# A change to a kernel

A Trainium2 kernel in raw Bass. Each change is traced through the code before it is run; then its result is given, and at the end why.

## The inputs

From the reference program:

~~~python
kernel_name = 'mk_flamingo_gated_d4_seqx_r8_97fbf6'
~~~

The reference program's inputs, by name, type and shape:

~~~text
x: float32 [2, 512, 128]
ctx_1024: float32 [2, 77, 128]
mask_1x1xSxS2_bk1: bool [1, 1, 512, 77]
mask_BxSx1_ik1: int32 [2, 512, 1]
g_xattn: float32 [4]
g_ffn: float32 [4]
L0_xattn_Wq: float32 [128, 128]
L0_xattn_Wk: float32 [128, 128]
L0_xattn_Wv: float32 [128, 128]
L0_xattn_Wp: float32 [128, 128]
L0_xattn_bp: float32 [128]
L0_xattn_lq1: float32 [4]
L0_xattn_lk1: float32 [4]
L0_xattn_lq2: float32 [4]
L0_xattn_lk2: float32 [4]
L0_xattn_subln_w: float32 [8]
L0_ffn_router_w: float32 [128, 8]
L0_ffn_w1: float32 [8, 128, 512]
L0_ffn_w2: float32 [8, 512, 128]
L1_xattn_Wq: float32 [128, 128]
L1_xattn_bq: float32 [128]
L1_xattn_Wk: float32 [128, 128]
L1_xattn_bk: float32 [128]
L1_xattn_Wv: float32 [128, 128]
L1_xattn_bv: float32 [128]
L1_xattn_Wo: float32 [128, 128]
L1_xattn_bo: float32 [128]
L1_ffn_W_r: float32 [128, 128]
L1_ffn_W_k: float32 [128, 128]
L1_ffn_W_v: float32 [128, 128]
L1_ffn_mu_r: float32 [128]
L1_ffn_mu_k: float32 [128]
L2_xattn_Wq: float32 [128, 128]
L2_xattn_bq: float32 [128]
L2_xattn_Wk: float32 [128, 128]
L2_xattn_bk: float32 [128]
L2_xattn_Wv: float32 [128, 128]
L2_xattn_bv: float32 [128]
L2_xattn_Wo: float32 [128, 128]
L2_xattn_bo: float32 [128]
L2_ffn_router_w: float32 [8, 128]
L2_ffn_router_bias: float32 [8]
L2_ffn_sw1: float32 [128, 256]
L2_ffn_sw3: float32 [128, 256]
L2_ffn_sw2: float32 [256, 128]
L2_ffn_ew1: float32 [8, 128, 128]
L2_ffn_ew2: float32 [8, 128, 128]
L3_xattn_Wq: float32 [128, 128]
L3_xattn_bq: float32 [128]
L3_xattn_Wk: float32 [128, 128]
L3_xattn_bk: float32 [128]
L3_xattn_Wv: float32 [128, 128]
L3_xattn_bv: float32 [128]
L3_xattn_Wo: float32 [128, 128]
L3_xattn_bo: float32 [128]
L3_ffn_mosa_router_w: float32 [128, 8]
L3_ffn_mosa_wqkv: float32 [128, 8, 192]
L3_ffn_mosa_wo: float32 [512, 128]
L3_ffn_dense_wqkv: float32 [128, 8, 192]
L3_ffn_dense_wo: float32 [512, 128]
~~~

## The kernel

This version passes the check below. Parts that the changes do not touch are left out, as marked.

~~~python
from contextlib import ExitStack
import numpy as np
import concourse.bass as bass
from concourse import mybir
F32 = mybir.dt.float32
I32 = mybir.dt.int32
U8 = mybir.dt.uint8
BF16 = mybir.dt.bfloat16
ALU = mybir.AluOpType
ACT = mybir.ActivationFunctionType
AX = mybir.AxisListType
D = 128
B = 2
T = 512
N = B * T
NT = N // 128
TB = T // 128
SK = 77
E = 8
CAP = N // E
F = 512
EPS = 1e-5
BIG = 3.0e38
NEG = -1.0e30
LAMBDA_INIT = 0.8 - 0.6 * float(np.exp(-0.3 * 4))
ATTN = [dict(layer=0, nsub=4, nh=8, scale=0.5),
        dict(layer=2, nsub=2, nh=8, scale=8 ** -0.5),
        dict(layer=3, nsub=2, nh=4, scale=128 ** -0.5)]
for _c in ATTN:
# ... lines 30 to 36 stand in the diff
HEAD0 = ((0, 3), (3, 3), (6, 2))
WIDE0 = 32 * NG
def first_bank(u, half):
    return 3 if (u, half) == (0, 1) else 0
def chunk0(g, c):
    return (c * CUT, min(CUT, GK - c * CUT))
PREFETCHED = (1, 5, 7)
# ... lines 44 to 51 left out
ROT = 32
# ... lines 53 to 58 left out
def tiles_done(n):
    r, i = divmod(n, len(TURNS))
# ... lines 61 to 67 left out
    at = 2 * (RING.index((kind, n)) % 2)
# ... lines 69 to 110 left out
def before(a, name):
    return sum(signals(c)[name] for c in ATTN[1:a])
def columns(*widths):
    at, out = 0, {}
# ... lines 115 to 144 left out
    put("slot0", np.tile(CAP * np.arange(8.0), (128, 8)))
# ... lines 146 to 181 left out
    at = np.arange(T)
# ... lines 183 to 194 left out
def build(nc, A, out):
    with ExitStack() as ctx:
        sems = {}
        def S(name):
            if name not in sems:
                sems[name] = ctx.enter_context(nc.semaphore(name))
            return sems[name]
        def sb(name, shape, dt=F32):
            return ctx.enter_context(nc.sbuf_tensor(name, shape, dt))
        PS = ctx.enter_context(nc.psum_tensor("PS", [128, 8, 512], F32))
# ... lines 205 to 209 left out
        ctxr = sb("ctxr", [128, B, 8 * SK])
        ctxf = ctxr[:].rearrange("p b k -> p (b k)")
        wa = sb("wa", [128, 4, 4, 128])
        wa0, wa1, wa2, wa3 = (wa[:, n] for n in range(4))
# ... lines 214 to 231 left out
        def C(name, p=128):
            lo, hi = CONST[name]
            return cst[0:p, lo:hi]
# ... lines 235 to 243 left out
        ident = C("ident")
# ... lines 245 to 259 left out
        WIDE = [None] + [keys[:, 1024 + 512 * n:1536 + 512 * n].rearrange("p (n f) -> p n f", n=2) for n in range(2)]
# ... lines 261 to 269 left out
        VA = [va8, va8, sb("va16", [128, B, 2, 3, 68])]
# ... lines 271 to 274 left out
        PT = sb("PT", [128, 4, T])
# ... lines 276 to 293 left out
        r8t = sb("r8t", [128, 10, 8])
        ein = PT[:, 2:4].rearrange("p a t -> p (a t)")
# ... lines 296 to 298 left out
        hparts = [htokf.bitcast(BF16)[:, 0:1024], htokf.bitcast(BF16)[:, 1024:2048], den[:, 0].bitcast(BF16)]
        eparts = [eo[:].rearrange("p z f -> p (z f)").bitcast(BF16)[:, 0:256], eo[:].rearrange("p z f -> p (z f)").bitcast(BF16)[:, 256:512],
                  den[:, 3].bitcast(BF16)[:, 0:256]]
        left_h = [den[:, 1 + b] for b in range(B)]
        left_e = [den[:, 3, 256 + 128 * z:384 + 128 * z] for z in range(2)]
        destb = sq[:].rearrange("p b t -> p (b t)")
        gateb = xc[:].rearrange("p b t -> p (b t)")
# ... lines 306 to 309 left out
        rt = sb("rt", [128, 10, 64])
        QK = [wmoe[:, r * 2 * T:(r + 1) * 2 * T].rearrange("p (j t) -> p j t", j=2) for r in range(2)]
        PR = [wmoe[:, (2 + r) * 2 * T:(3 + r) * 2 * T].rearrange("p (z t) -> p z t", z=2) for r in range(2)]
        PTR = [PTB[:, 2 * r:2 * r + 2] for r in range(2)]
        SW = [den[:, 2 * r:2 * r + 2] for r in range(2)]
# ... lines 315 to 330 left out
        spz = [rt[:, 0:8, :].rearrange("p (q a) c -> p q (a c)", q=4),
# ... lines 332 to 341 left out
        head = CONST["tri"][0]
        PART = {"first": ("const", 0, head), "const": ("const", head, CONST["_"]),
                "x0": ("xT", 0, T), "x1": ("xT", T, N)}
        loads = [[("first", cst[:, 0:head]), ("x0", xb[0])],
                 [("x1", xb[1])],
                 [("wa0", wa0), ("ctx", ctxr[:, :, 0:GK]), ("cols", cols[:])],
                 [("const", cst[:, head:])],
                 [("ctx8", ctxr[:, :, GK:]), ("rw0", rw0[:]), ("w1", wmoe[:, 0:E * F]), ("w2", wmoe[:, E * F:2 * E * F])],
# ... lines 350 to 357 stand in the diff
        @block.sync
        def _(sp):
            for n, group in enumerate(loads):
                if n == lot["wm"]:
                    sp.wait_ge(S("x_ready"), 2 * 6)
                if n == lot["ew1"]:
# ... lines 364 to 404 left out
        class Chain:
            def __init__(self, eng, name):
                self.eng, self.name, self.n = eng, name, 0
            def __call__(self, ins):
                self.n += 1
                ins.then_inc(S(self.name), 1)
                self.eng.wait_ge(S(self.name), self.n)
        @block.tensor
        def _(pe):
            def mm(o, l, r, start=True, stop=True):
                return nc.tensor.matmul(o, l, r, start=start, stop=stop, skip_group_check=True)
            def keep_clock(bank, *widths):
                for w in widths:
                    mm(PS[:, bank, 0:w], ident, cst[:, 0:w])
            def ln_centre(i, b):
                if i > 0:
                    pe.wait_ge(S("x_ready"), 2 * i + b - 1)
                else:
                    arrived(pe, *(("first", "x0") if b == 0 else ("x1",)))
                mm(PS[:, centre_bank(i, b), :], C("center"), xb[b]).then_inc(S("ln_centered"), 1)
            def ln_variance(i, b):
                pe.wait_ge(S("ln_act"), 2 * (2 * i + b) + 1)
                for t in range(TB):
                    last = mm(PS[:, spread_bank(i, b), t:t + 1], sq[:, b, t * 128:(t + 1) * 128], C("mean"))
                last.then_inc(S("ln_var"), 1)
            def ln_spread(i, b):
                pe.wait_ge(S("ln_rstd"), 2 * i + b + 1)
                for t in range(TB):
                    last = nc.tensor.transpose(PS[:, spread_bank(i, b), t * 128:(t + 1) * 128],
                                               rstd[:, b, t:t + 1].to_broadcast([128, 128]), ident)
                last.then_inc(S("ln_bcast"), 1)
            def layernorm(i):
                for part in (ln_centre, ln_variance, ln_spread):
                    if part is ln_spread:
                        pe.wait_ge(S("ln_act"), 4 * i + 2)
# ... lines 440 to 461 stand in the diff
                    mm(PS[0:WIDE0, bank, :], wqk0[:, 0, s * WIDE0:(s + 1) * WIDE0], h[u // 4]).then_inc(S("l0_query"), 1)
                def scores(u, half):
                    pe.wait_ge(S("l0_q_placed"), u + 1)
                    at = first_bank(u, half)
                    if u == 1 and half == 0:
                        pe.wait_ge(S("l0_max"), 1)
                    elif u:
                        pe.wait_ge(S("l0_max"), 2 * u + half)
                    b, s = divmod(u, 4)
# ... lines 471 to 476 left out
                def turn_max(u):
                    pe.wait_ge(S("l0_max"), 2 * u + 2)
                    for t in range(TB):
                        last = nc.tensor.transpose(PS[0:WIDE0, 7, t * 128:(t + 1) * 128], mxn[:, t, :], ident)
                    last.then_inc(S("l0_max_turned"), 1)
                def turned_scores(u, c):
                    b, s = divmod(u, 4)
                    for g in range(NG):
                        rows, (c0, m) = slice(32 * g, 32 * g + 32), chunk0(g, c)
                        if u or c:
                            pe.wait_ge(S("l0_exps"), 6 * u + 3 * c + g - 2)
                        mm(PS[0:m, 3 + g, :], KA0[rows, b, s, c0:c0 + m], QA0[rows, u, :]).then_inc(S("l0_turned_scores"), 1)
# ... lines 489 to 519 left out
                for b in range(B):
                    for c in range(2):
                        c0, m = chunk0(0, c)
# ... lines 523 to 593 left out
            def attention(a, i, w):
                c = ATTN[a]
                nsub, nh = c["nsub"], c["nh"]
                chunks = c["chunks"]
# ... lines 598 to 625 left out
                def turn_keys(u, *js):
                    if u == 0 and js[0] == 0:
                        pe.wait_ge(s_("q_placed"), before(a, "q_placed") + nsub * B)
                    for j in js:
# ... lines 630 to 632 left out
                        elif j == 2 and u == 3:
                            pe.wait_ge(s_("y_placed"), before(a, "y_placed") + 1)
                    turned = lambda j, t: nc.tensor.transpose(
                        PS[0:chunks[j][1], TURNED_BANK[a][j], t * 128:(t + 1) * 128],
                        WQS[u % 2][:, t, chunks[j][0]:chunks[j][0] + chunks[j][1]], ident)
                    first = 3 if a == 1 else 2
                    done = before(a, "exps") + (TB if a == 1 else 2) * u
                    pe.wait_ge(s_("exps"), done + (3 if a == 1 else 1))
# ... lines 641 to 643 left out
                    pe.wait_ge(s_("exps"), done + (4 if a == 1 else 2))
# ... lines 645 to 648 left out
                def weigh(u, j):
# ... lines 650 to 653 left out
                    if j == 0 and u > 0:
                        pe.wait_ge(s_("o_taken"), before(a, "o_taken") + u)
# ... lines 656 to 661 left out
                def turn(b):
                    pe.wait_ge(s_("o_taken"), before(a, "o_taken") + nsub * (b + 1))
                    if b == 1:
                        pe.wait_ge(s_("y_placed"), before(a, "y_placed") + 1)
# ... lines 666 to 668 left out
                    last.then_inc(s_("turned"), 1)
                def project(b):
                    pe.wait_ge(s_("att_done"), before(a, "att_done") + b + 1)
# ... lines 672 to 686 left out
                for u in range(len(units)):
# ... lines 688 to 707 left out
                    if units[u][1] == nsub - 1:
# ... lines 709 to 718 left out
                pe.wait_ge(s_("y_placed"), before(a, "y_placed") + B)
            def moe():
                arrived(pe, "rw0")
                for b in range(B):
                    if b == 0:
                        ln_centre(1, 1)
                    else:
                        ln_variance(1, 1)
                        keep_clock(2, 512)
                        ln_spread(1, 1)
                        keep_clock(2, 512)
                    pe.wait_ge(S("ln_h"), 2 + b + 1)
                    for t in range(TB):
                        n = b * TB + t
# ... lines 733 to 765 stand in the diff
                pe.wait_ge(S("moe_bcopied"), 4)
                def up(e):
                    if e >= 2:
                        pe.wait_ge(S("moe_gelu"), e - 1)
                    for f in range(4):
                        last = mm(PS[:, 4 + e % 2, f * 128:(f + 1) * 128], w1[:, e, f * 128:(f + 1) * 128],
                                  ein[:, e * CAP:(e + 1) * CAP])
# ... lines 773 to 781 left out
                def combine(e):
                    pe.wait_ge(S("moe_GT"), e + 1)
                    for n, part in enumerate(eparts):
# ... lines 785 to 892 left out
            def final_layer():
# ... lines 894 to 907 left out
                def values(n, bank):
# ... lines 909 to 916 left out
                def scores(n):
# ... lines 918 to 924 left out
                    at, to = ring_banks("turn", n).start, 0
# ... lines 926 to 1116 left out
        def _(act):
            A_ = nc.scalar.activation
# ... lines 1119 to 1128 left out
            def context(a, kbias, kfunc, obias):
                nsub = ATTN[a]["nsub"]
                s_ = lambda n: S("at_" + n)
                act.wait_ge(s_("keys"), before(a, "keys") + 1)
                act.wait_ge(S("bias_padded"), 16 * 4)
                A_(small[:, 11 + a:12 + a], PS[:, KBANK[a], 400:401], ACT.Identity, bias=V(obias))
                for s in range(nsub):
                    src = PS[:, KBANK[a], s * 154:s * 154 + 154]
                    dst = (kT if a == 1 else KA3)[:, s, :]
                    last = A_(dst, src, kfunc, bias=bias(kbias, s))
                last.then_inc(s_("k_placed"), 1)
            def attention(a, i, qbias):
                c = ATTN[a]
                nsub = c["nsub"]
                s_ = lambda n: S("at_" + n)
                layernorm(i)
                for b in range(B):
                    for s in range(nsub):
                        act.wait_ge(s_("query"), before(a, "query") + nsub * b + s + 1)
# ... lines 1148 to 1150 left out
                chunks = c["chunks"]
                def project(b):
                    act.wait_ge(s_("projected"), before(a, "projected") + b + 1)
                    A_(yb[:, b, :], PS[:, 7, :], ACT.Identity, bias=small[:, 11 + a:12 + a]).then_inc(s_("y_placed"), 1)
# ... lines 1155 to 1159 left out
                def weights(u, t):
                    act.wait_ge(s_("pool_diffs"), TB * u + t + 1)
                    tile = WQS[u % 2][:, t, :]
                    A_(tile, tile, ACT.Exp, scale=c["scale"]).then_inc(s_("exps"), 1)
                def half_weights(u, half):
                    act.wait_ge(s_("diffs"), 2 * u + half + 1)
                    tiles = WQS[u % 2][:, 2 * half:2 * half + 2, 0:c["rows"]]
                    A_(tiles, tiles, ACT.Exp, scale=c["scale"]).then_inc(s_("exps"), 1)
                def copy(u, j):
                    m = chunks[j][1]
                    act.wait_ge(s_("turned_keys"), before(a, "turned_keys") + u * len(chunks) + j + 1)
                    nc.scalar.copy(WK[a][j][0:m, :], PS[0:m, TURNED_BANK[a][j], :]).then_inc(s_("by_act"), 1)
# ... lines 1172 to 1204 left out
            def attention0():
                def place(u, bank):
                    act.wait_ge(S("l0_query"), u + 1)
                    nc.scalar.copy(QA0[:, u, :], PS[0:WIDE0, bank, :]).then_inc(S("l0_q_placed"), 1)
                def weights(u, c):
                    for g in range(NG):
                        m = chunk0(g, c)[1]
                        act.wait_ge(S("l0_turned_scores"), 6 * u + 3 * c + g + 1)
                        A_(P0[3 * c + g][0:m, :], PS[0:m, 3 + g, :], ACT.Exp, scale=0.5).then_inc(S("l0_exps"), 1)
                def root(b):
                    act.wait_ge(S("l0_rms_eps"), b + 1)
                    A_(rmsr[:, b, :, :], rms[:, b, :].rearrange("p (t n) -> p t n", t=TB), ACT.Sqrt).then_inc(S("l0_rms_r"), 1)
                def project(b):
                    act.wait_ge(S("l0_projected"), b + 1)
                    A_(yb[:, b, :], PS[:, 7, :], ACT.Identity, bias=V("bp")).then_inc(S("l0_y_placed"), 1)
# ... lines 1220 to 1222 left out
                def sums(u):
                    act.wait_ge(S("l0_weighed"), u + 1)
                    nc.scalar.copy(oT, PS[0:WIDE0, 6, :]).then_inc(S("l0_o_placed"), 1)
# ... lines 1226 to 1240 left out
            def moe():
                ln_squares(1, 1)
                for b in range(B):
                    act.wait_ge(S("moe_logits"), b + 1)
                    nc.scalar.copy(hparts[0][:, b * T:(b + 1) * T], PS[:, 4 + b, :])
                    nc.scalar.copy(left_h[b], PS[:, 4 + b, :]).then_inc(S("moe_htok"), 1)
# ... lines 1247 to 1259 stand in the diff
                        act.wait_ge(S("moe_down"), e - 1)
                    A_(hid[:, e % 2, :], PS[:, 4 + e % 2, :], ACT.Gelu_apprx_tanh).then_inc(S("moe_gelu"), 1)
            def linear():
                layernorm(2)
                for b in range(B):
                    act.wait_ge(S("lin_num"), b + 1)
                    nc.scalar.copy(yb[:, b, :], PS[:, 2 * b, :]).then_inc(S("lin_numc"), 1)
                for b in range(B):
                    act.wait_ge(S("lin_proj"), b + 1)
                    act.wait_ge(S("lin_att"), b + 1)
                    A_(yb[:, b, :], PS[:, 6 + b, :], ACT.Identity, bias=V("bo1")).then_inc(S("lin_y"), 1)
            def rwkv():
                layernorm(3)
                for b in range(B):
                    act.wait_ge(S("ln_h"), 2 * 3 + b + 1)
                    for mu, dst in ((0, xc), (1, sq)):
                        A_(dst[:, b, :], hp[:, b, 0:T], ACT.Identity, scale=small[:, 6 + mu:7 + mu]).then_inc(S("mix_previous"), 1)
                for b in range(B):
                    act.wait_ge(S("mix_up"), 2 * b + 1)
                    A_(yb[:, b, :], PS[:, 4 + 2 * b, :], ACT.Sigmoid).then_inc(S("mix_act"), 1)
                    act.wait_ge(S("mix_up"), 2 * b + 2)
                    A_(PTB[:, b, :], PS[:, 5 + 2 * b, :], ACT.Relu).then_inc(S("mix_act"), 1)
            def experts():
                ln_squares(5, 1)
                act.wait_ge(S("ex_logits"), 1)
                A_(rt[:, 0, :], PS[:, 6, 0:64], ACT.Sigmoid).then_inc(S("ex_sig"), 1)
# ... lines 1286 to 1293 left out
            def final_layer():
# ... lines 1295 to 1302 left out
                def router(b):
                    act.wait_ge(S("sp_router"), b + 1)
                    nc.scalar.copy(wk[32 * b:32 * b + 8, :], PS[0:8, (7, 5)[b], :]).then_inc(S("sp_work"), 1)
# ... lines 1306 to 1308 left out
                def values(n, k, bank):
                    act.wait_ge(S("d_values"), k + 1)
                    nc.scalar.copy(VD[n], PS[:, bank, :]).then_inc(S("d_v_placed"), 1)
                def exps(n):
                    r, i = divmod(n, 3)
                    to = 0
# ... lines 1315 to 1326 left out
                def turned(n):
                    act.wait_ge(S("d_groups"), n + 1)
                    if n >= 2:
                        act.wait_ge(S("d_weighed"), 2 * (n - 1))
                    width = 128 * sum(t + 1 for t in TURNS[n % 3])
                    nc.scalar.copy(PTR[n % 2][:, :, 0:width], PS[:, 4:6, 0:width]).then_inc(S("d_turned"), 1)
                def take(r):
                    b, q = divmod(r, 4)
                    act.wait_ge(S("d_weighed"), 6 * (r + 1))
                    nc.scalar.copy(AVT[:, b, q, :], PS[:, 6, :]).then_inc(S("d_taken"), 1)
                def sparse(b, s):
                    if s == "angles":
                        act.wait_ge(S("sp_product"), made(b, s))
                        nc.scalar.copy(placed[b], PS[0:PLACED, 7, :]).then_inc(S("sp_taken"), 1)
                    elif s in ("gather", "q", "k", "v", "weights", "sums"):
                        to = {"gather": xg[b], "q": sqk[:, 0, :], "k": sqk[:, 1, :], "v": spv[:, 0, :],
                              "weights": spv[:, 1, :], "sums": spo}[s]
                        act.wait_ge(S("sp_product"), made(b, s))
                        nc.scalar.copy(to, PS[:, 7, :]).then_inc(S("sp_taken"), 1)
                    elif s == "slots":
                        act.wait_ge(S("sp_taken"), made(b, s))
                        A_(sps[:, 0, :], slot[:, 8:16], ACT.Exp, scale=-1.0).then_inc(S("sp_exps"), 1)
                    elif s == "scores":
                        act.wait_ge(S("sp_diff"), 1)
                        A_(spp, sdiff, ACT.Exp, scale=HP ** -0.5).then_inc(S("sp_exps"), 1)
# ... lines 1352 to 1358 left out
                def widened(r):
# ... lines 1360 to 1362 left out
                    nc.scalar.copy(wide.rearrange("p (t z w) -> p t z w", t=TB, z=2),
                                   recd[:].unsqueeze(3).to_broadcast([128, TB, 2, 64])).then_inc(S("d_wide"), 1)
# ... lines 1365 to 1391 left out
                nc.scalar.copy(sdiff, PS[:, 7, :]).then_inc(S("d_taken"), 1)
            arrived(act, "cols")
            A_(tg[:], V("g"), ACT.Tanh).then_inc(S("gates"), 1)
            act.wait_ge(S("lam_dots"), 2)
            A_(small[:, 2:4], small[:, 0:2], ACT.Exp).then_inc(S("gates"), 1)
# ... lines 1397 to 1405 left out
        def _(dve):
# ... lines 1407 to 1418 left out
                    for b in range(B):
                        part(i, b)
            def widen(dst, src, width):
                n = src.shape[2]
                return v.tensor_copy(dst.rearrange("p (t n w) -> p t n w", t=TB, n=n),
                                     src.unsqueeze(3).to_broadcast([128, TB, n, width]))
# ... lines 1425 to 1447 stand in the diff
                nsub, nh = c["nsub"], c["nh"]
                chunks = c["chunks"]
                s_ = lambda n: S("at_" + n)
                layernorm(i)
                units = [(b, s) for b in range(B) for s in range(nsub)]
                def masked(u, t):
# ... lines 1454 to 1457 left out
                    v.tensor_tensor(tile.rearrange("p (g i k) -> p g i k", g=4, k=SK),
                                    PS[:, 0:4, t % 2 * 154:t % 2 * 154 + 154].rearrange("p g (i k) -> p g i k", k=SK),
                                    mbias[:, t, :].unsqueeze(1).unsqueeze(1).to_broadcast([128, 4, 2, SK]),
# ... lines 1461 to 1464 left out
                    link(v.tensor_reduce(m, tile.rearrange("p (h k) -> p h k", k=SK), AX.X, ALU.max))
                    v.tensor_scalar(m, m, 0.5 * NEG, None, ALU.max).then_inc(s_("max_taken"), 1)
                def differences(u):
                    m = mx[:].rearrange("p z n -> p (z n)").rearrange("p (g t) -> p g t", t=TB)
                    src = PS[:, 0:4, 0:TB * SK].rearrange("p g (t k) -> p g t k", k=SK)
                    dve.wait_ge(s_("scores"), before(a, "scores") + u + 1)
                    link(v.tensor_reduce(m, src, AX.X, ALU.max))
                    if u > 1:
                        dve.wait_ge(s_("turned_keys"), before(a, "turned_keys") + len(chunks) * (u - 1))
                    for half in range(2):
                        tiles = slice(2 * half, 2 * half + 2)
                        v.tensor_tensor(WQS[u % 2][:, tiles, 0:c["rows"]].rearrange("p t (g k) -> p t g k", k=SK),
                                        src[:, :, tiles].rearrange("p g t k -> p t g k"),
                                        m[:, :, tiles].rearrange("p g t -> p t g").unsqueeze(3).to_broadcast([128, 2, 4, SK]),
                                        ALU.subtract).then_inc(s_("diffs"), 1)
                def take(u):
                    b, s = units[u]
                    dve.wait_ge(s_("weighed"), before(a, "weighed") + u + 1)
# ... lines 1483 to 1489 left out
                def place(b):
                    dve.wait_ge(s_("turned"), before(a, "turned") + b + 1)
                    v.tensor_copy(att[:, b, :], PS[:, 7, :]).then_inc(s_("att_done"), 1)
                def add(b):
                    dve.wait_ge(s_("y_placed"), before(a, "y_placed") + b + 1)
# ... lines 1495 to 1501 left out
                def copy(u, j):
                    m = chunks[j][1]
                    dve.wait_ge(s_("turned_keys"), before(a, "turned_keys") + u * len(chunks) + j + 1)
                    v.tensor_copy(WK[a][j][0:m, :], PS[0:m, TURNED_BANK[a][j], :]).then_inc(s_("by_dve"), 1)
# ... lines 1506 to 1533 left out
            def attention0():
# ... lines 1535 to 1542 left out
                def values():
                    dve.wait_ge(S("pool_set"), POOL_SET["first"])
                    vm = C("vmask0", CUT).rearrange("p (c f) -> p c f", c=2)
# ... lines 1546 to 1585 left out
                def mean_squares(b):
# ... lines 1587 to 1592 left out
                    v.reciprocal(rms[:, b, :], rms[:, b, :]).then_inc(S("l0_rms_eps"), 1)
# ... lines 1594 to 1632 left out
                        scale(0)
                    elif u == 7:
                        add(0)
                take(NU - 1)
                mean_squares(1)
                ln_eps(1, 0)
                scale(1)
# ... lines 1640 to 1685 stand in the diff
                dve.wait_ge(S("pool_set"), POOL_SET["iota"])
# ... lines 1687 to 1702 stand in the diff
                        dve.wait_ge(S("moe_combined"), e - 1)
                    v.tensor_scalar(GB[:, e % 2, :], destb[:], C("slotid")[:, e:e + 1], None,
                                    ALU.is_equal).then_inc(S("moe_GT"), 1)
                    dve.wait_ge(S("moe_down"), e + 1)
                    hi, mid, lo = (part[:, e % 2 * 128:e % 2 * 128 + 128] for part in eparts)
                    out_, left = PS[:, 6 + e % 2, 0:128], left_e[e % 2]
                    v.tensor_copy(hi, out_).then_inc(S("moe_eo"), 1)
                    dve.wait_ge(S("moe_eo"), 3 * e + 1)
                    link(v.tensor_tensor(left, out_, hi, ALU.subtract))
                    v.tensor_copy(mid, left).then_inc(S("moe_eo"), 1)
                    dve.wait_ge(S("moe_eo"), 3 * e + 2)
                    v.tensor_tensor(lo, left, mid, ALU.subtract).then_inc(S("moe_eo"), 1)
                dve.wait_ge(S("moe_combined"), E)
                for b in range(B):
                    link(v.tensor_tensor(yb[:, b, :], gateb[:, b * T:(b + 1) * T], PS[:, 2 + b, :], ALU.mult))
                    residual(b, 4)
            def linear():
# ... lines 1720 to 1728 left out
                v.tensor_tensor(ksh[:], PS[:, 5, 256:288].rearrange("p (b f) -> p b f", b=B),
                                C("head8").unsqueeze(1).to_broadcast([128, B, 16]), ALU.mult).then_inc(S("lin_features"), 1)
# ... lines 1731 to 1734 left out
                for b in range(B):
# ... lines 1736 to 1738 left out
                    widen(xc[:, b, :], rmsr[:, b, :, :], 8).then_inc(S("lin_rec"), 1)
# ... lines 1740 to 1761 left out
            def experts():
                ln_eps(5, 1)
                ln_scale(5, 1)
                def routing():
# ... lines 1766 to 1782 left out
                    v.tensor_tensor(rt[:, 9, :], rt[:, 4, :], rt[:, 2, :], ALU.add).then_inc(S("ex_comb"), 1)
# ... lines 1784 to 1808 left out
            def final_layer():
                v.memset(wk, 0.0).then_inc(S("sp_marks"), 1)
                def maxima(n):
# ... lines 1812 to 1822 left out
                    to = 0
# ... lines 1824 to 1827 left out
                def rope_queries():
                    first = QK[0][:, 0, :]
# ... lines 1830 to 1874 left out
                def sparse(b, s):
                    def product():
                        dve.wait_ge(S("sp_product"), made(b, s))
                    if s == "columns":
# ... lines 1879 to 1884 left out
                        for t in range(1, TB):
                            ins = v.tensor_tensor(selT[:, 1, t * 16:t * 16 + 16], selT[:, 1, t * 16 - 16:t * 16],
# ... lines 1887 to 1890 left out
                    elif s == "turns":
                        product()
                        for c in range(B):
                            for j in range(2):
                                ins = v.tensor_copy(trig[64 * c:64 * c + ROT, j, :], PS[64 * c + ROT * j:64 * c + ROT * j + ROT, 7, :])
# ... lines 1896 to 1913 left out
                    elif s in ("out0", "out1"):
                        a = int(s[-1])
                        product()
                        for c in range(B):
                            for z in range(2):
                                ins = v.tensor_tensor(
# ... lines 1920 to 1967 left out
            for n in range(2):
                to = wqk0[:, n].rearrange("p (s g r) -> p s g r", s=4, g=NG)
                of = wa0[:, n].rearrange("p (s r) -> p s r", s=4)
                v.tensor_copy(to[:, :, 0:2, 0:12], of[:, :, 0:24].rearrange("p s (g r) -> p s g r", g=2)).then_inc(S("l0_widened"), 1)
                v.tensor_copy(to[:, :, 2, 0:8], of[:, :, 24:32]).then_inc(S("l0_widened"), 1)
            arrived(dve, "cols", "first")
            link(v.tensor_tensor(small[:, 8:12], V("lq1"), V("lk1"), ALU.mult))
            v.tensor_reduce(small[:, 0:1], small[:, 8:12], AX.X, ALU.add).then_inc(S("lam_dots"), 1)
            dve.wait_ge(S("lam_dots"), 1)
            link(v.tensor_tensor(small[:, 8:12], V("lq2"), V("lk2"), ALU.mult))
            v.tensor_reduce(small[:, 1:2], small[:, 8:12], AX.X, ALU.add).then_inc(S("lam_dots"), 1)
# ... lines 1979 to 1996 left out
        def _(pool):
# ... lines 1998 to 2002 left out
            def widen(a):
                arrived(pool, f"wa{ATTN[a]['layer']}")
                pool.wait_ge(S("wide_cleared"), 1)
                for n in range(2):
                    to = WIDE[a][:, n, :].rearrange("p (r w) -> p r w", w=32)
                    last = g.tensor_copy(to[:, :, 0:16], wa[:, a + 1, n, :].rearrange("p (r w) -> p r w", w=16))
                last.then_inc(S("at_wide"), 1)
            def build(b):
                if b == 0:
                    pool.wait_ge(S("at_k_placed"), 1)
                for s in range(ATTN[1]["nsub"]):
                    g.tensor_tensor(KA[1][:, b, s, :].rearrange("p (i k) -> p i k", k=SK),
                                    kT[:, s, b * SK:(b + 1) * SK].unsqueeze(1).to_broadcast([128, 2, SK]),
                                    C("kmaskp").unsqueeze(2).to_broadcast([128, 2, SK]), ALU.mult).then_inc(S("at_k_built"), 1)
            def differences():
                for u in range(B * ATTN[1]["nsub"]):
                    for t in range(TB):
                        tile = WQS[u % 2][:, t, :].rearrange("p (n k) -> p n k", k=SK)
                        pool.wait_ge(S("at_max_taken"), TB * u + t + 1)
                        g.tensor_tensor(tile, tile, mx[:, t % 2, :].unsqueeze(2).to_broadcast([128, 8, SK]),
                                        ALU.subtract).then_inc(S("at_pool_diffs"), 1)
            def final_layer():
                layernorm(7)
                def first_keys():
                    keys_, turned = QK[0][:, 1, :], SW[0][:, 1, :]
# ... lines 2028 to 2031 left out
                    g.tensor_tensor(keys_, keys_, turned, ALU.add).then_inc(S("d_roped"), 1)
                def rope(r):
                    qk, turned = QK[r % 2], SW[r % 2]
                    table = lambda name: C3(name).unsqueeze(1).to_broadcast([128, 2, T])
                    pool.wait_ge(S(f"d_moved_{r % 2}"), 64 * ((r + r % 2) // 2))
                    g.tensor_tensor(turned, turned, table("ropes"), ALU.mult).then_inc(S("d_roped"), 1)
                    g.tensor_tensor(qk, qk, table("ropec"), ALU.mult).then_inc(S("d_roped"), 1)
                    pool.wait_ge(S("d_roped"), 3 * r + 1)
                    g.tensor_tensor(qk, qk, turned, ALU.add).then_inc(S("d_roped"), 1)
                pool.wait_ge(S("pool_set"), POOL_SET["last"])
                first_keys()
                def sparse_rope():
                    turned = trig[:, 2:4]
# ... lines 2045 to 2047 left out
                    g.tensor_tensor(turned, turned, table(1), ALU.mult).then_inc(S("sp_roped"), 1)
                    g.tensor_tensor(sqk, sqk, table(0), ALU.mult).then_inc(S("sp_roped"), 1)
                    pool.wait_ge(S("sp_roped"), 2)
                    g.tensor_tensor(sqk, sqk, turned, ALU.add).then_inc(S("sp_roped"), 1)
# ... lines 2052 to 2061 left out
            arrived(pool, "first")
            for b in range(B):
                for z in range(2):
                    g.tensor_copy(VA0[:, b, z, :, :, 24:27],
                                  C("vone0", CUT).rearrange("p (g c i) -> p g c i", g=NG, c=2)).then_inc(S("pool_set"), 1)
# ... lines 2067 to 2069 left out
            arrived(pool, "const")
            for a, one, nh in ((0, "vone8", 8), (2, "vone16", 4)):
                for b in range(B):
                    for z in range(2):
                        last = g.tensor_copy(VA[a][:, b, z, :, 64:64 + nh], C(one).rearrange("p (c n) -> p c n", n=nh))
                        last.then_inc(S("pool_set"), 1)
            layernorm(1)
# ... lines 2077 to 2085 stand in the diff
            g.tensor_copy(mask3f[:], mask3).then_inc(S("pool_set"), 1)
            layernorm(2)
            layernorm(3)
            pool.wait_ge(S("x_ready"), 2 * 4)
            layernorm(4)
            differences()
            layernorm(5)
# ... lines 2093 to 2103 left out
def layout(i):
    f = np.float32
    A = {}
    A["xT"] = i["x"].reshape(N, D).T
# ... lines 2108 to 2169 left out
~~~

## The check

Each version is built for the chip and then run in the instruction-level simulator with its race detector on. The run must end, and the outputs must be finite and agree with the reference within bounds. A version can fail by a data race, a semaphore race, a deadlock, NaN or inf, wrong values, a read of memory that it has not written, or a refusal by the build. The simulator fills memory that was never written with NaN and refuses most reads of bytes that still belong to an earlier tile.

## Change 1, to the kernel above

~~~diff
--- before.py
+++ after.py
@@ -30,7 +30,8 @@
     _c["rows"] = _c["nh"] * SK
     _c["chunks"] = [(c, min(128, _c["rows"] - c)) for c in range(0, _c["rows"], 128)]
 KBANK = [4, 7, 6]
-VBANK = [(6, 6), (2, 4), (2, 3)]
+VBANK = [(6, 6), (2, 4), (3, 5)]
+VFIRST = [0, 0, 1]
 NG = 3
 GK = 3 * SK
 CUT = 116
@@ -350,8 +351,8 @@
                  [("rows", rows[:]), ("wa1", wa1), ("wf1", wf1[:])],
                  [("wa2", wa2), ("maskq", maskq[:]),
                   ("mask3", mask3)],
+                 [("wa3", wa3)],
                  [("sw13", sw13[:]), ("sw2", sw2[:]), ("ew1", wlate[:, 0:1024]), ("ew2", wlate[:, 1024:2048])],
-                 [("wa3", wa3)],
                  [("const3", cst3[:]), ("wd", wd[:]), ("wod", wod[:]), ("wom", wom[0:64]), ("wom", wom[64:128])],
                  [("wm", wm[:])]]
         lot = {name: n for n, group in enumerate(loads) for name, _ in group}
@@ -440,22 +441,22 @@
                         keep_clock(centre_bank(i, 0), 512, 256)
                     for b in range(B):
                         part(i, b)
-            def context(a, w, vbias):
+            def context_keys(a, w, vbias):
                 c = ATTN[a]
-                nsub, chunks = c["nsub"], c["chunks"]
                 s_ = lambda n: S("at_" + n)
                 arrived(pe, f"wa{c['layer']}", "ctx8")
                 pe.wait_ge(s_("wide"), a)
-                for s in range(nsub):
+                for s in range(c["nsub"]):
                     last = mm(PS[:, KBANK[a], s * 154:s * 154 + 154], WIDE[a][:, 1, s * 128:(s + 1) * 128], ctxr[:, :, 0:SK])
                 if vbias:
                     last = mm(PS[:, KBANK[a], 400:401], w[:, 3, :], V(vbias))
                 last.then_inc(s_("keys"), 1)
-                for b in range(B):
-                    for j, (c0, m) in enumerate(chunks):
-                        o = PS[0:m, VBANK[a][b] + j // 4, (j % 4) * 128:(j % 4) * 128 + 128]
-                        last = mm(o, ctxr[:, b, c0:c0 + m], w[:, 2, :])
-                    last.then_inc(s_("values"), 1)
+            def context_values(a, w, b):
+                for j, (c0, m) in enumerate(ATTN[a]["chunks"]):
+                    k = VFIRST[a] + j
+                    o = PS[0:m, VBANK[a][b] + k // 4, (k % 4) * 128:(k % 4) * 128 + 128]
+                    last = mm(o, ctxr[:, b, c0:c0 + m], w[:, 2, :])
+                last.then_inc(S("at_values"), 1)
             def attention0():
                 def query(u, bank):
                     s = u % 4
@@ -733,33 +734,37 @@
                         nc.tensor.transpose(PS[:, 4 + b, t * 128:(t + 1) * 128], h[b][:, t * 128:(t + 1) * 128], ident)
                         last = mm(PS[:, 6, n * 8:n * 8 + 8], h[b][:, t * 128:(t + 1) * 128], rw0[:, 0:8])
                     last.then_inc(S("moe_logits"), 1)
+                context_keys(1, wa2, "bv2")
                 pe.wait_ge(S("moe_htok"), 2)
-                context(1, wa2, "bv2")
-                pe.wait_ge(S("at_k_placed"), 1)
-                keep_clock(0, 512)
+                context_values(1, wa2, 0)
                 pe.wait_ge(S("moe_choice"), 2)
-                mm(PS[:, 7, 0:64], C("tri"), rt[:, 3, :], stop=False)
-                mm(PS[:, 7, 0:64], C("ones"), rt[:, 4, :], start=False).then_inc(S("moe_cum"), 1)
-                keep_clock(0, 512, 512)
+                mm(PS[:, 0, 0:64], C("tri"), rt[:, 3, :], stop=False)
+                for t in range(1, NT):
+                    last = mm(PS[:, 0, 8 * t:64], C("ones"), rt[:, 3, 0:64 - 8 * t], start=False, stop=(t == NT - 1))
+                last.then_inc(S("moe_cum"), 1)
+                context_values(1, wa2, 1)
+                context_keys(2, wa3, "bv3")
+                for b in range(B):
+                    context_values(2, wa3, b)
+                def turned(row):
+                    for t in range(NT):
+                        last = nc.tensor.transpose(PS[:, 6 + t // 4, (t % 4) * 128:(t % 4) * 128 + 128],
+                                                   r8t[:, row, t:t + 1].to_broadcast([128, 128]), ident)
+                    last.then_inc(S("moe_slots"), 1)
+                pe.wait_ge(S("at_k_placed"), 2)
+                pe.wait_ge(S("moe_choice"), 3)
+                turned(6)
                 for t in range(NT):
                     pe.wait_ge(S("moe_G"), t + 1)
-                    pe.wait_ge(S("moe_parts"), t // TB + 1)
+                    pe.wait_ge(S("moe_parts"), (1, 4)[t // TB])
                     for n, part in enumerate(hparts):
                         for k in range(2):
                             last = mm(PS[:, k, :], part[:, t * 128:(t + 1) * 128], GB[:, t % 2, k * 512:(k + 1) * 512],
                                       start=(t == 0 and n == 0), stop=(t == NT - 1 and n == 2))
                     last.then_inc(S("moe_gathered"), 1)
-                pe.wait_ge(S("at_v_placed"), 2)
-                context(2, wa3, "bv3")
-                pe.wait_ge(S("at_k_placed"), 2)
-                for t in range(NT):
-                    last = nc.tensor.transpose(PS[:, 4 + t // 4, (t % 4) * 128:(t % 4) * 128 + 128],
-                                               r8t[:, 5, t:t + 1].to_broadcast([128, 128]), ident)
-                last.then_inc(S("moe_slots"), 1)
-                for t in range(NT):
-                    last = nc.tensor.transpose(PS[:, 6 + t // 4, (t % 4) * 128:(t % 4) * 128 + 128],
-                                               r8t[:, 6, t:t + 1].to_broadcast([128, 128]), ident)
-                last.then_inc(S("moe_slots"), 1)
+                    if t == 1:
+                        pe.wait_ge(S("moe_bcopied"), 2)
+                        turned(5)
                 arrived(pe, "w1", "w2")
                 pe.wait_ge(S("at_v_placed"), 4)
                 pe.wait_ge(S("moe_ein"), 2)
@@ -1247,13 +1252,16 @@
                 act.wait_ge(S("moe_choice"), 1)
                 A_(rt[:, 2, :], rt[:, 1, :], ACT.Exp).then_inc(S("moe_exp"), 1)
                 context(1, "bk2", ACT.Identity, "bo2")
+                act.wait_ge(S("moe_parts"), 2)
+                nc.scalar.copy(hparts[1][:, T:N], left_h[1]).then_inc(S("moe_parts"), 1)
                 context(2, "bk3", ACT.Tanh, "bo3")
-                act.wait_ge(S("moe_slots"), 1)
-                for k in range(2):
-                    nc.scalar.copy(destb[:, k * 512:(k + 1) * 512], PS[:, 4 + k, :]).then_inc(S("moe_bcopied"), 1)
-                act.wait_ge(S("moe_slots"), 2)
-                for k in range(2):
-                    nc.scalar.copy(gateb[:, k * 512:(k + 1) * 512], PS[:, 6 + k, :]).then_inc(S("moe_bcopied"), 1)
+                for n, to in enumerate((gateb, destb)):
+                    act.wait_ge(S("moe_slots"), n + 1)
+                    for k in range(2):
+                        nc.scalar.copy(to[:, k * 512:(k + 1) * 512], PS[:, 6 + k, :]).then_inc(S("moe_bcopied"), 1)
+                A_(r8t[:, 9, :], r8t[:, 6, :], ACT.Gelu_apprx_tanh)
+                act.wait_ge(S("moe_gathered"), NT)
+                nc.scalar.copy(ein[:, 512:1024], PS[:, 1, :]).then_inc(S("moe_ein"), 1)
                 for e in range(E):
                     act.wait_ge(S("moe_up"), e + 1)
                     if e >= 2:
@@ -1425,23 +1433,22 @@
             def residual(b, gate):
                 v.scalar_tensor_tensor(xb[b], yb[:, b, :], tg[:, gate:gate + 1], xb[b], ALU.mult,
                                        ALU.add).then_inc(S("x_ready"), 1)
-            def context(a):
+            def place_values(a, b, z):
                 c = ATTN[a]
                 nh, chunks = c["nh"], c["chunks"]
                 s_ = lambda n: S("at_" + n)
                 vm = C("vmask8" if nh == 8 else "vmask16").rearrange("p (c f) -> p c f", f=64)
                 full = [j for j, (_, m) in enumerate(chunks) if m == 128]
-                for b in range(B):
-                    dve.wait_ge(s_("values"), before(a, "values") + b + 1)
-                    for z in range(2):
-                        n = len(full)
-                        v.tensor_tensor(VA[a][:, b, z, 0:n, 0:64],
-                                        PS[:, VBANK[a][b], 0:n * 128].rearrange("p (c f) -> p c f", f=128)[:, :, z * 64:z * 64 + 64],
-                                        vm[:, 0:n, :], ALU.mult)
-                        m = chunks[-1][1]
-                        at = (n % 4) * 128 + z * 64
-                        last = v.tensor_tensor(VA[a][0:m, b, z, n, 0:64], PS[0:m, VBANK[a][b] + n // 4, at:at + 64], vm[0:m, n, :],
-                                               ALU.mult)
+                n, first = len(full), VFIRST[a] * 128
+                dve.wait_ge(s_("values"), before(a, "values") + b + 1)
+                v.tensor_tensor(VA[a][:, b, z, 0:n, 0:64],
+                                PS[:, VBANK[a][b], first:first + n * 128].rearrange("p (c f) -> p c f", f=128)[:, :, z * 64:z * 64 + 64],
+                                vm[:, 0:n, :], ALU.mult)
+                m = chunks[-1][1]
+                at = (VFIRST[a] + n) % 4 * 128 + z * 64
+                last = v.tensor_tensor(VA[a][0:m, b, z, n, 0:64], PS[0:m, VBANK[a][b] + (VFIRST[a] + n) // 4, at:at + 64], vm[0:m, n, :],
+                                       ALU.mult)
+                if z == 1:
                     last.then_inc(s_("v_placed"), 1)
             def attention(a, i, layer):
                 c = ATTN[a]
@@ -1640,46 +1647,47 @@
                 ln_scale(1, 0)
                 place(1)
                 add(1)
-            def first_max(vals, out_, tmp, m):
+            def first_max(vals, out_, tmp, m, done=None):
                 v3 = lambda t: t.rearrange("p (t e) -> p t e", e=8)
                 link(v.tensor_reduce(m, v3(vals), AX.X, ALU.max))
                 link(v.tensor_tensor(v3(tmp), v3(vals), m.unsqueeze(2).to_broadcast([128, 8, 8]), ALU.is_equal))
                 link(v.tensor_tensor(tmp, tmp, C("firstw"), ALU.mult))
                 link(v.tensor_reduce(m, v3(tmp), AX.X, ALU.max))
-                link(v.tensor_tensor(v3(out_), v3(tmp), m.unsqueeze(2).to_broadcast([128, 8, 8]), ALU.is_equal))
+                last = v.tensor_tensor(v3(out_), v3(tmp), m.unsqueeze(2).to_broadcast([128, 8, 8]), ALU.is_equal)
+                if done is None:
+                    link(last)
+                else:
+                    last.then_inc(done, 1)
             v3 = lambda t: t.rearrange("p (t e) -> p t e", e=8)
             def moe():
-                def split(b):
+                def less_high(b):
                     dve.wait_ge(S("moe_htok"), b + 1)
+                    return v.tensor_tensor(left_h[b], left_h[b], hparts[0][:, b * T:(b + 1) * T], ALU.subtract)
+                def less_middle(b):
                     at = slice(b * T, (b + 1) * T)
-                    link(v.tensor_tensor(left_h[b], left_h[b], hparts[0][:, at], ALU.subtract))
-                    link(v.tensor_copy(hparts[1][:, at], left_h[b]))
                     v.tensor_tensor(hparts[2][:, at], left_h[b], hparts[1][:, at], ALU.subtract).then_inc(S("moe_parts"), 1)
                 arrived(dve, "const")
                 ln_eps(1, 1)
-                split(0)
+                link(less_high(0))
+                link(v.tensor_copy(hparts[1][:, 0:T], left_h[0]))
+                less_middle(0)
                 ln_scale(1, 1)
                 dve.wait_ge(S("moe_logits"), 2)
                 link(v.tensor_copy(rt[:, 0, :], PS[:, 6, 0:64]))
                 link(v.tensor_reduce(r8t[:, 0, :], v3(rt[:, 0, :]), AX.X, ALU.max))
                 v.tensor_tensor(v3(rt[:, 1, :]), v3(rt[:, 0, :]), r8t[:, 0, :].unsqueeze(2).to_broadcast([128, 8, 8]),
                                 ALU.subtract).then_inc(S("moe_choice"), 1)
-                first_max(rt[:, 0, :], rt[:, 3, :], rt[:, 5, :], r8t[:, 1, :])
-                link(v.memset(rt[:, 4, 0:8], 0.0))
-                for t in range(1, NT):
-                    ins = v.tensor_tensor(rt[:, 4, t * 8:t * 8 + 8], rt[:, 4, t * 8 - 8:t * 8], rt[:, 3, t * 8 - 8:t * 8],
-                                          ALU.add)
-                    if t < NT - 1:
-                        link(ins)
-                ins.then_inc(S("moe_choice"), 1)
+                first_max(rt[:, 0, :], rt[:, 3, :], rt[:, 5, :], r8t[:, 1, :], S("moe_choice"))
+                dve.wait_ge(S("moe_choice"), 2)
+                link(v.tensor_tensor(rt[:, 7, :], C("slot0"), rt[:, 3, :], ALU.mult))
+                link(v.tensor_reduce(r8t[:, 3, :], v3(rt[:, 7, :]), AX.X, ALU.add))
                 dve.wait_ge(S("moe_exp"), 1)
                 link(v.tensor_reduce(r8t[:, 7, :], v3(rt[:, 2, :]), AX.X, ALU.add))
-                link(v.reciprocal(r8t[:, 6, :], r8t[:, 7, :]))
+                v.reciprocal(r8t[:, 6, :], r8t[:, 7, :]).then_inc(S("moe_choice"), 1)
+                less_high(1).then_inc(S("moe_parts"), 1)
                 dve.wait_ge(S("moe_cum"), 1)
-                link(v.tensor_tensor(rt[:, 6, :], PS[:, 7, 0:64], rt[:, 3, :], ALU.mult))
+                link(v.tensor_tensor(rt[:, 6, :], PS[:, 0, 0:64], rt[:, 3, :], ALU.mult))
                 link(v.tensor_reduce(r8t[:, 2, :], v3(rt[:, 6, :]), AX.X, ALU.add))
-                link(v.tensor_tensor(rt[:, 7, :], C("slot0"), rt[:, 3, :], ALU.mult))
-                link(v.tensor_reduce(r8t[:, 3, :], v3(rt[:, 7, :]), AX.X, ALU.add))
                 link(v.tensor_scalar(r8t[:, 4, :], r8t[:, 2, :], float(CAP), 4096.0, ALU.is_gt, ALU.mult))
                 link(v.tensor_tensor(r8t[:, 4, :], r8t[:, 4, :], r8t[:, 3, :], ALU.add))
                 link(v.scalar_tensor_tensor(r8t[:, 5, :], r8t[:, 2, :], -1.0, r8t[:, 4, :], ALU.add, ALU.add))
@@ -1687,16 +1695,18 @@
                 for t in range(NT):
                     if t >= 2:
                         dve.wait_ge(S("moe_gathered"), t - 1)
-                    if t == 2:
-                        split(1)
-                    elif t == 4:
-                        context(1)
                     v.tensor_scalar(GB[:, t % 2, :], pool_iota[:], r8t[:, 5, t:t + 1], None,
                                     ALU.is_equal).then_inc(S("moe_G"), 1)
+                    if t == 1:
+                        for b in range(B):
+                            for z in range(2):
+                                place_values(1, b, z)
+                        dve.wait_ge(S("moe_parts"), 3)
+                        less_middle(1)
+                    elif 3 <= t < 7:
+                        place_values(2, *divmod(t - 3, 2))
                 dve.wait_ge(S("moe_gathered"), NT)
-                for k in range(2):
-                    v.tensor_copy(ein[:, k * 512:(k + 1) * 512], PS[:, k, :]).then_inc(S("moe_ein"), 1)
-                context(2)
+                v.tensor_copy(ein[:, 0:512], PS[:, 0, :]).then_inc(S("moe_ein"), 1)
                 dve.wait_ge(S("moe_bcopied"), 4)
                 for e in range(E):
                     if e >= 2:
@@ -2077,9 +2087,9 @@
             pool.wait_ge(S("x_ready"), 2)
             g.memset(keys[:, 1024:2048], 0.0).then_inc(S("wide_cleared"), 1)
             widen(1)
+            widen(2)
             for b in range(B):
                 build(b)
-            widen(2)
             arrived(pool, "maskq", "mask3")
             pool.wait_ge(S("moe_GT"), 2)
             g.tensor_scalar(mbias[:], maskq[:], NEG, None, ALU.mult).then_inc(S("pool_set"), 1)
~~~

### Trace

1. Hunks in order.
 - VBANK[2] goes from (2,3) to (3,5), and VFIRST = [0,0,1] is new: column offsets in the PSUM value banks.
 - The wa3 load group moves ahead of the sw13/ew1 group.
 - PE: `context` splits into `context_keys` and `context_values`.
 - PE moe: keys and values of both contexts are issued before the gather. The running count moves from bank 7 to bank 0. `turned(6)` and `turned(5)` share banks 6 and 7.
 - ACT: it takes the b=1 middle part, gateb before destb, a Gelu into r8t row 9, and half of ein.
 - DVE: `place_values(a, b, z)`, `first_max(..., done)`, the split into `less_high`/`less_middle`, and reordered routing.
 - Pool: `widen(2)` moves before `build`.

2. Loads and Pool. `widen(2)` now precedes `build`, and it waits on wa3 and `wide_cleared`. The group holding wa3 sits before the guarded ew1 lot, so no printed sync wait is added ahead of it. WIDE[2] is keys[:, 1536:2048], covered by the memset of 1024:2048. Lines 364-404 are left out; the printed lookup goes by name through `lot`. `context_keys(2)` waits `at_wide` >= 2, met by this second widen. `build` waits `at_k_placed` 1, which needs only `at_wide` 1. No cycle.

3. Keys of context 1 now run before `moe_htok` 2. They write bank 7, while the htok copies read banks 4 and 5, and DVE reads logits in bank 6. Bank 7's last printed reader is ACT's layer-0 `project`, ordered through `l0_y_placed`, the DVE add, and `x_ready` 2 in `ln_centre(1, 1)`. Values (1, 0) still wait `moe_htok` 2.

4. Running count. Could the shifted sums be wrong? `tri` puts the in-tile rank into columns 0:64 with start. Then for t=1, `ones` times rt3[:, 0:56] goes into 8:64; for t=4, rt3[:, 0:32] into 32:64; for t=7, rt3[:, 0:8] into 56:64. Block 7 receives blocks 6, 5, ..., 0: exactly the earlier tiles' counts. The first matmul sets the written bits of all 64 columns and the later ones lack start, so they add, as the Trainium skill's PSUM page states. DVE reads bank 0 after `moe_cum` 1, and the gather reuses bank 0 only after `moe_G` 1, which DVE issues after linked reads. The arithmetic closes.

5. `moe_choice`. Increments: subtract gives 1, first_max gives 2, reciprocal gives 3, all on DVE. DVE itself waits 2 before using rt3. ACT waits 1, PE waits 2 and then 3. Row 6 is therefore complete before `turned(6)`.

6. `moe_parts`. `less_middle(0)` gives 1, `less_high(1)` gives 2, ACT's copy after its wait for 2 gives 3, `less_middle(1)` after its wait for 3 gives 4. PE uses (1, 4)[t // TB]: 1 for t=0..3, 4 for t=4..7. Each level has one possible incrementer. The read of left_h[1] in `less_middle(1)` follows its own write because the wait for 3 implies 2.

7. Deadlock. DVE writes G for t=0 and t=1, then waits `at_values` 2 and `moe_parts` 3.
 - PE issues values (1, 1) after `moe_choice` 2, already given.
 - ACT reaches its copy after context 1, whose keys PE issued early.
 - PE's `turned(6)` needs `at_k_placed` 2: ACT context 2 needs `at_keys` 2, issued just before.
 - After the t=1 gather PE waits `moe_bcopied` 2, which needs `moe_slots` 1 from `turned(6)`.
 - DVE at t=2 needs `moe_gathered` 1, at t=7 needs 6; neither depends on destb.
 - At t=3..6 DVE calls place_values(2, 0, 0) through (2, 1, 1), waiting `at_values` 3 and 4, issued before the gather.
 Every wait is met.

8. Banks 6 and 7. `turned(6)` covers both, after `at_k_placed` 2, so ACT's reads of both key banks have finished. `turned(5)` waits `moe_bcopied` 2, the two gateb copies. Row 5 is linked before G. ACT's order fills gateb from slots 1 and destb from slots 2, matching the rows.

9. Gelu into r8t row 9. The tile has 10 rows. Row 6 is written before `moe_choice` 3, and ACT comes after `moe_slots` 1, which follows it. No printed reader uses row 9.

10. ein. ACT copies bank 1 and DVE bank 0, both after `moe_gathered` 8. PE waits `moe_ein` 2, which needs both increments, so no partial count satisfies it.

11. Value banks. Context 1 has 616 rows: chunks of 128 four times and 104. For b=0, k=0..3 fill bank 2 and k=4 uses bank 3 columns 0:128; b=1 fills bank 4 and bank 5 columns 0:128. Context 2 has 308 rows: 128, 128, 52, with k=1..3, at columns 128:512 of bank 3 or 5. Its remainder: (1+2) % 4 * 128 = 384, plus 64z, which matches the read. For a=1, (0+4) % 4 = 0 in the next bank, also matching. No bytes overlap. A start matmul clears bits, not data, so the context 1 remainder survives.

12. Question: can PE write bank 3 for context 2 while DVE reads its columns 0:128 for context 1? PE issues values (2, 0) with no wait for `at_v_placed`, and DVE's place (1, 0) waits only for `at_values` 1. Semaphores do not order that pair, and the same holds for bank 5. The Trainium skill says simultaneous access of two engines to one bank and quadrant collides even at disjoint columns.
 On timing, after `moe_cum` PE has five value matmuls, the keys, then six value matmuls. DVE has linked routing operations, two 1024-wide comparisons and the bank 2 read before it touches bank 3. PE is likely finished first, provided wa3 has arrived. The bytes are disjoint, so a byte-level race is absent; a bank-level test on ordering alone would object.

13. Later users. `up` writes banks 4 and 5 after `at_v_placed` 4 and `moe_ein` 2. Combine writes banks 2 and 3 later on the same queue. `v_placed` increments only at z == 1, twice per context, totalling 4. Earlier DVE writes precede the increment on a strict FIFO engine.

14. Forecast. Counts, values and waits close everywhere. The riskiest new access is the shared use of banks 3 and 5 in step 12: no semaphore orders it, but the columns 0:128 against 128:512 keep the bytes apart, and PE's lead makes overlap in time unlikely. A bank conflict remains the main alternative; a pass is slightly favoured.

Verdict before the run: it passes the check (chance of passing: 60 in 100).

### Result

The version failed with a data race.

~~~text
PsumBankConflict: PSUM bank conflict (core 0): DVE READ(PS) and the earlier PE WRITE(PS) both use PSUM bank 3, partitions 0-31, and nothing orders them: the earlier instruction is PE instruction #370 and engine DVE is only synchronized with PE instructions through #360.
Prior Instruction I-727 :  PE Matmult out=[dt.float32@PS_set+1792:[[4096, 128], [1, 128]]] in=[dt.float32@wa_set+1792:[[2048, 128], [1, 128]], dt.float32@ctxr_set+128:[[1232, 128], [1, 128]]] start_tensor_calc=True stop_tensor_calc=True tile_size=(128, 128) tile_position=(0, 0) 
Current Instruction I-3748 : DVE TensorTensor out=[dt.float32@va8_set+288:[[1440, 104], [1, 64]]] in=[dt.float32@PS_set+1536:[[4096, 104], [1, 64]], dt.float32@cst_set+1119:[[1429, 104], [1, 64]]] op=AluOpType.mult 
~~~

## Trying a fix

Step 12 found this pair: PE's context 2 write at PS+1792 starts at column 256 of bank 3, while DVE's remainder read at PS+1536 starts at column 0. DVE is synchronized only through PE #360, before #370. Bank 5 has the same gap for b=1.

~~~diff
--- before.py
+++ after.py
@@ -746,4 +746,5 @@
                 context_keys(2, wa3, "bv3")
                 for b in range(B):
+                    pe.wait_ge(S("at_v_placed"), b + 1)
                     context_values(2, wa3, b)
                 def turned(row):
~~~

Counts 1 and 2 come after DVE's last reads of banks 3 and 5, so both context 2 writes are ordered. DVE reaches those increments after G for t=1, needing only the running count and context 1 values, all issued earlier by PE; no cycle appears. The ACT copy awaited through moe_parts 3 comes later. The remaining risk is a second fault hidden by the first, in left-out buffer aliases or banks; a pass is favoured. Chance of passing: 82 in 100.

The patched version passed the check.

The run confirms that the PE wait orders the conflicting pair; it was not run on a chip, and bank 5's wait was not tested alone. It cures the fault. Context 2's values for each `b` now wait for DVE's context 1 placement of that `b`, and all PE work queued behind them waits for both placements. The forecast's "needing only" is false: DVE also waits for `moe_exp` and `pool_set`. "DVE's last reads" holds for context 1 alone: `place_values(2, ...)` reads both banks again.

## Why change 1 failed

The rule, which the check enforces and the Trainium skill's PSUM page gives for the chip, is that two engines using one PSUM bank in the same 32-partition quadrant need an ordering, even on disjoint columns. Before the change, `pe.wait_ge(S("at_v_placed"), 2)` ahead of `context(2, wa3, "bv3")` supplied it.

The result on a chip could be wrong: the PSUM page says that such an overlap raises `PSUM_COLLISION` and that colliding reads return wrong data. Whether the two accesses overlap in time on a chip was not tested.

The trace in hindsight. Step 12 found the pair and then excused it: "The bytes are disjoint, so a byte-level race is absent", and PE's lead makes overlap unlikely. The check's data race includes a PSUM bank conflict, and the step had already noted that "a bank-level test on ordering alone would object". It let expected timing decide, while a lead is no ordering: PE's `pe.wait_ge(s_("wide"), a)` can hold it for wa3 and Pool. Step 14 repeated that weighing, and step 7 only showed that waits are met, not that the banks are ordered.

The printed diff showed the loss: the earlier kernel also shared bank 3 between the contexts, and the change deletes the wait that protected it without a replacement. The recounts of steps 4 to 11 hold, and the patched version showed no second fault.

To carry over. When a change moves PE matmuls ahead of a wait and lets two results share a PSUM bank, require an ordering, by one semaphore or a chain of them, between each other engine's access and each PE write of that bank in the same quadrant; disjoint columns and an expected lead do not count.
